# A change to a kernel

A Trainium2 kernel in raw Bass. Each change is traced through the code before it is run; then its result is given, and at the end why.

## The inputs

From the reference program:

~~~python
kernel_name = 'mk_gnn_ffn_d2_gnn_r8_3aae04'
~~~

The reference program's inputs, by name, type and shape:

~~~text
x: float32 [2500, 256]
src: int32 [40000]
dst: int32 [40000]
edge_type_8: int32 [40000]
L0_gnn_W1: float32 [8, 256, 256]
L0_gnn_self_w1: float32 [256, 256]
L0_gnn_b1: float32 [256]
L0_gnn_W2: float32 [8, 256, 256]
L0_gnn_self_w2: float32 [256, 256]
L0_gnn_b2: float32 [256]
L0_ffn_Wg: float32 [8, 256]
L0_ffn_bg: float32 [8]
L0_ffn_W1: float32 [8, 1024, 256]
L0_ffn_b1: float32 [8, 1024]
L0_ffn_W2: float32 [8, 256, 1024]
L0_ffn_b2: float32 [8, 256]
L1_gnn_W1: float32 [256, 256]
L1_gnn_b1: float32 [256]
L1_gnn_W2: float32 [256, 256]
L1_gnn_b2: float32 [256]
L1_gnn_W3: float32 [256, 128]
L1_gnn_b3: float32 [128]
L1_gnn_Wp: float32 [128, 256]
L1_gnn_bp: float32 [256]
L1_ffn_Wr: float32 [256, 8]
L1_ffn_br: float32 [8]
L1_ffn_ln_g: float32 [8, 256]
L1_ffn_ln_b: float32 [8, 256]
L1_ffn_W1: float32 [8, 256, 1024]
L1_ffn_b1: float32 [8, 1024]
L1_ffn_W2: float32 [8, 1024, 256]
L1_ffn_b2: float32 [8, 256]
~~~

## The kernel

This version passes the check below. Parts that the changes do not touch are left out, as marked.

~~~python
from collections import namedtuple
from contextlib import ExitStack, contextmanager
import concourse.bass as bass
from concourse import mybir
F32 = mybir.dt.float32
U32 = mybir.dt.uint32
F16 = mybir.dt.float16
F32R = mybir.dt.float32r
I32 = mybir.dt.int32
ALU = mybir.AluOpType
ACT = mybir.ActivationFunctionType
AX = mybir.AxisListType
P = 128
NODES = 2500
D = 256
KD = D // P
TILES = -(-NODES // P)
NPAD = TILES * P
# ... lines 19 to 23 left out
ECH = -(-ETILES // P)
ELASTCH = ETILES - (ECH - 1) * P
REL = 8
# ... lines 27 to 36 left out
NARROW = 32
NARROWS = NPAD // NARROW
PER = P // NARROW
# ... lines 40 to 46 left out
NODEW = (0, KD * D, 2 * KD * D, 2 * KD * D + KD * D // 2, 2 * KD * D + KD * D // 2 + D)
ACCW = D + 1
E = 8
H = 1024
# ... lines 51 to 56 left out
W1E = KD * H
UNITW = KD * H
W2E = HC * D
WE = W1E + W2E
RING = E // 2
UNITS = 2 * (E - RING) * 2
# ... lines 63 to 66 left out
RELW = KD * (REL + 1) * D
SCRATCH = 4 * D + H
SLOTCOLS = max(HOTROWS * GROUP * P, 2 * H + 2 * D)
# ... lines 70 to 76 left out
    def __init__(self, eng, sem, base=0):
        self.eng, self.sem, self.base, self.n = eng, sem, base, 0
# ... lines 79 to 84 left out
        self.sem, self.base = sem, 0
# ... lines 86 to 88 left out
class Program:
    def __init__(self, nc, a, out, ctx):
        self.nc, self.a, self.out = nc, a, out
        def sb(name, shape, dt=F32):
            return ctx.enter_context(nc.sbuf_tensor(name, shape, dt))
        self.x = sb("x_all", [P, TILES * D])
        self.acc = sb("acc", [P, TILES * ACCW])
        self.wsmall = sb("w_small", [P, KD * D])
        self.wgate = sb("w_gate", [P, KD * E])
# ... lines 98 to 128 left out
        self.added = [Count(ctx.enter_context(nc.semaphore(f"added_to_rows{s}"))) for s in range(2)]
# ... lines 130 to 135 left out
        self.tab_rel = dram("tab_rel", [NPAD * REL, D])
# ... lines 137 to 140 left out
        self.split_weights = dram("split_weights", [UNITS // 2, P, 2 * WE])
# ... lines 142 to 151 left out
    def scoped(self, ctx, name, cols):
        self.scopes += 1
        return ctx.enter_context(self.nc.sbuf_tensor(f"{name}_{self.scopes}", [P, cols], F32))
    @contextmanager
    def relational_memory(self):
        with ExitStack() as ctx:
            halves = self.scoped(ctx, "relation_halves", 2 * RELW + 4 * D)
            self.relw = [halves[:, k * RELW:(k + 1) * RELW] for k in range(2)]
            self.row_halves = [[halves[:, 2 * RELW + (s * 2 + k) * D:2 * RELW + (s * 2 + k + 1) * D].bitcast(F32R) for k in range(2)]
# ... lines 161 to 164 left out
            self.raw = rest[:, RINGROWS * ACCW:RINGROWS * ACCW + RELW]
            self.rest = rest[:, RINGROWS * ACCW + RELW:]
            self.units = [self.rest[:, k * 2 * UNITW:(k + 1) * 2 * UNITW] for k in range(2)]
            self.count_work = self.rest[:, 4 * UNITW:4 * UNITW + COUNTWORK]
            yield
    @contextmanager
    def ring_memory(self):
        with ExitStack() as ctx:
            self.big = self.scoped(ctx, "ring", RING * 2 * WE)
            high = [self.big[:, e * 2 * WE:e * 2 * WE + WE] for e in range(RING)]
            self.rows = high[RING - 1][:, 0:RINGROWS * D]
            self.units = high[0:2]
            self.count_work = high[2][:, 0:COUNTWORK]
# ... lines 178 to 194 left out
    def working(self):
        with ExitStack() as ctx:
# ... lines 197 to 199 left out
            self.onehots = slots[:, 0:HOTROWS * GROUP * P]
            sc = self.scratch
            self.low_sum = [sc[:, (4 + s) * D:(5 + s) * D] for s in range(2)]
            self.third_bias, self.bias_turned = sc[:, 6 * D:6 * D + D // 2], sc[:, 6 * D + D // 2:6 * D + D // 2 + 2 * KD + 1]
            yield
    def acc_tile(self, i, width=D):
        return self.acc[:, bass.ds(i * ACCW, width)]
    def x_tile(self, i):
        return self.x[:, bass.ds(i * D, D)]
    def run(self):
        a = self.a
        with self.relational_memory(), self.working():
# ... lines 212 to 224 stand in the diff
                self.mixture(0)
            self.experts(0, self.xsum)
        with self.working(), self.count_memory():
            self.statistics(second=True)
            self.transform(self.prep_norm, self.node_groups(0), self.tab_node, halves=True, keep=True)
            for layer in range(3):
                self.node_layer(layer)
        with self.ring_memory():
            with self.working():
                self.mixture(1)
            self.experts(1, self.out)
    def mixture(self, m):
        self.statistics(residual=m == 0, fetch=self.first_experts(1) if m else None)
        self.transform(self.prep_norm, self.gate_groups(), self.tab_node, kept=True, fetch=self.store_x((self.xsum, self.out)[m]),
                       experts=m)
# ... lines 240 to 274 left out
    def edge_layout(self, fetch):
        nc, a = self.nc, self.a
        W = ECH * P
        with ExitStack() as ctx:
# ... lines 279 to 281 left out
            raw, whole, part = at[0:3], at[3], at[4]
# ... lines 283 to 291 left out
            first, n, groups, base4, end4, valid4, shift, weight, of_bucket = (sc[0:TILES, 6 * ECH + k:6 * ECH + k + 1] for k in range(9))
# ... lines 293 to 300 left out
            (fetched, high_ready, x_loaded, padded, loaded, link, numbered, compared, bounded, counted, based, spread_ready, spread,
             keys_ready, turned, chosen, placed, ranked, done) = sem(
                "fetched", "high_ready", "x_loaded", "padded", "loaded", "link", "numbered", "compared", "bounded", "counted", "based",
                "spread_ready", "spread", "keys_ready", "turned", "chosen", "placed", "ranked", "done")
            @block.gpsimd
            def _(pool):
                for r, fill in zip(raw, (NPAD - 1, 0, 0)):
# ... lines 308 to 311 left out
            def _(act):
                act.wait_ge(fetched, 16 * (KD + 1))
                self.high_weights(act, high_ready)
            @block.sync
            def _(sp):
                sp.wait_ge(padded, 3)
                for r, name in zip(raw, names):
# ... lines 319 to 325 left out
                n = fetch(sp, fetched)
                sp.wait_ge(x_loaded, 16 * self.fetch_x(sp, x_loaded))
                sp.wait_ge(fetched, 16 * n)
            @block.vector
            def _(dve):
# ... lines 331 to 333 left out
                v.tensor_single_scalar(whole, raw[0], 7, ALU.arith_shift_right)
                step(v.tensor_single_scalar(part, raw[0], 5, ALU.arith_shift_right))
# ... lines 336 to 350 left out
                v.tensor_copy(dstf, raw[0])
                v.tensor_copy(srcf, raw[1])
                step(v.tensor_copy(g0, raw[2]))
                v.scalar_tensor_tensor(out=g0, in0=srcf, scalar=float(REL), in1=g0, op0=ALU.mult, op1=ALU.add)
                step(v.tensor_single_scalar(whole, raw[1], 7, ALU.arith_shift_right))
# ... lines 356 to 361 left out
                step(v.tensor_tensor(n, ps[0][0:TILES, 0:1], first, ALU.subtract))
                step(v.tensor_single_scalar(groups_int, n, float(GROUP - 1), ALU.add))
                step(v.tensor_single_scalar(groups_int, groups_int, 2, ALU.arith_shift_right))
                v.tensor_copy(groups, groups_int).then_inc(counted, 1)
                dve.wait_ge(based, 1)
                step(v.tensor_single_scalar(base4, ps[2][0:TILES, 0:1], float(GROUP), ALU.mult))
                v.scalar_tensor_tensor(out=end4, in0=groups, scalar=float(GROUP), in1=base4, op0=ALU.mult, op1=ALU.add)
                v.tensor_tensor(valid4, n, base4, ALU.add)
                v.scalar_tensor_tensor(out=shift, in0=first, scalar=1.0, in1=base4, op0=ALU.add, op1=ALU.subtract)
# ... lines 371 to 406 left out
                step(v.tensor_tensor(spans, ps[4][0:1, 0:NARROWS], firsts, ALU.subtract))
# ... lines 408 to 410 left out
            def _(pe):
# ... lines 412 to 421 left out
                t.matmul(ps[2][0:TILES, 0:1], self.tri[0:TILES, 0:TILES], groups, start=True, stop=True).then_inc(based, 1)
# ... lines 423 to 446 left out
    def small(self, to, of, rows=KD, bias=None, bias_to=None):
        def fetch(sp, loaded):
            sp.dma_start(to.rearrange("p (k o) -> p k o", k=rows), of.rearrange("(k p) o -> p k o", p=P)).then_inc(loaded, 16)
            if bias is not None:
                row = self.bias[:, 0:bias.shape[0]] if bias_to is None else bias_to
                sp.dma_start(row, self.spread(bias)).then_inc(loaded, 16)
            return 1 + (bias is not None)
        return fetch
    def relational(self, of, self_of, bias=None):
        to, own = self.raw[:, 0:KD * REL * D], self.raw[:, KD * REL * D:RELW]
        to, of = to.rearrange("p (k r o) -> p k r o", k=KD, r=REL), of.rearrange("r (k p) o -> p k r o", p=P)
        def fetch(sp, loaded):
            for k in range(KD):
# ... lines 460 to 462 left out
            return KD + self.small(own, self_of, bias=bias)(sp, loaded)
        return fetch
    def high_weights(self, act, ready):
        self.nc.scalar.activation(self.relw[0].bitcast(F32R), self.raw, ACT.Copy).then_inc(ready, 1)
    def low_weights(self, eng, engine, ready):
        eng.wait_ge(ready, 1)
        engine.tensor_tensor(self.relw[1].bitcast(F32R), self.raw, self.relw[0].bitcast(F32R), ALU.subtract)
# ... lines 470 to 473 left out
    def statistics(self, residual=False, second=False, fetch=None):
        nc = self.nc
        x3 = self.x[:, :].rearrange("p (t d) -> p t d", d=D)
        with self.stage_block() as (block, sem):
            link, variance, rooted, first_in, fetched, node_high = sem("link", "variance", "rooted", "first_in", "fetched", "node_high")
# ... lines 479 to 481 left out
            def _(sp):
                if fetch is not None:
                    fetch(sp)
                if not second:
                    return
                a, raw = self.a, self.node_raw
                self.small(raw[:, NODEW[0]:NODEW[1]], a["L1_gnn_W1"])(sp, first_in)
# ... lines 489 to 491 left out
                n = self.small(raw[:, NODEW[1]:NODEW[2]], a["L1_gnn_W2"], bias=a["L1_gnn_b1"])(sp, fetched)
                n += self.small(raw[:, NODEW[2]:NODEW[3]], a["L1_gnn_W3"], bias=a["L1_gnn_b2"], bias_to=self.wsmall[:, 0:D])(sp, fetched)
                n += self.small(raw[:, NODEW[3]:NODEW[4]], a["L1_gnn_Wp"], rows=1, bias=a["L1_gnn_b3"], bias_to=self.third_bias)(sp, fetched)
                n += self.gate_weights(a["L1_ffn_Wr"], a["L1_gnn_bp"], self.wsmall[:, D:2 * D])(sp, fetched)
                sp.dma_start(self.bias_turned, a["L1_gnn_bT"]).then_inc(fetched, 16)
                sp.wait_ge(fetched, 16 * (n + 1))
            @block.gpsimd
            def _(pool):
                if not second:
                    return
                for k, part in enumerate((slice(0, NODEW[1]), slice(NODEW[1], NODEW[4]))):
                    pool.wait_ge(node_high, k + 1)
                    nc.gpsimd.tensor_tensor(self.node_split[1][:, part], self.node_raw[:, part], self.node_split[0][:, part], ALU.subtract)
# ... lines 505 to 523 left out
            def _(act):
                if second:
                    act.wait_ge(first_in, 16)
                    nc.scalar.activation(self.node_split[0][:, 0:NODEW[1]], self.node_raw[:, 0:NODEW[1]], ACT.Copy).then_inc(node_high, 1)
                self.root(act, variance, rooted)
                if second:
                    act.wait_ge(fetched, 16 * 9)
                    nc.scalar.activation(self.node_split[0][:, NODEW[1]:], self.node_raw[:, NODEW[1]:], ACT.Copy).then_inc(node_high, 1)
# ... lines 532 to 544 left out
    def normed(self, to, i):
        return self.nc.vector.tensor_scalar(to, self.x_tile(i), self.mv[:, bass.ds(i * 2, 1)], self.rstd[:, bass.ds(i, 1)],
                                            ALU.subtract, ALU.mult)
    def prep_norm(self, i, s):
        return self.normed(self.hn[s][:, :], i)
    def prep_sum(self, i, s):
        return self.nc.vector.tensor_tensor(self.hn[s][:, :], self.acc_tile(i), self.bias[:, :], ALU.add)
    def prep_scaled(self, layer):
        bias, width = self.node_bias(layer), self.node_width(layer)
        def prep(i, s):
            return self.nc.vector.scalar_tensor_tensor(out=self.hn[s][:, 0:width], in0=self.acc_tile(i, width), scalar=self.dinv[:, bass.ds(i, 1)],
                                                       in1=bias[:, 0:width], op0=ALU.mult, op1=ALU.add)
        return prep
    def node_width(self, layer):
        return (D, D, D // 2)[layer]
    def node_bias(self, layer):
        return (self.bias, self.wsmall, self.third_bias)[layer]
# ... lines 562 to 569 left out
    def relation_groups(self):
        def self_term(ps, i, s):
            return self.nc.scalar.activation(self.acc_tile(i), ps, ACT.Copy)
        def relations(g):
            def put(ps, i, s):
                return self.nc.scalar.activation(self.stage[s][:, g * 512:(g + 1) * 512], ps, ACT.Copy)
            return put
        def weights(at, n):
            return [w[:, at:at + n].bitcast(F32R) for w in self.relw]
        groups = [([weights((KD * REL + k) * D, D) for k in range(KD)], D, self_term)]
        for g in range(REL * D // 512):
            groups.append(([weights(k * REL * D + g * 512, 512) for k in range(KD)], 512, relations(g)))
        return groups
# ... lines 583 to 587 left out
    def project_groups(self):
        def put(ps, i, s):
            return self.nc.scalar.activation(self.acc_tile(i), ps, ACT.Copy)
        return [(self.node_weights(3), D, put)]
    def gate_groups(self):
        def put(ps, i, s):
            return self.nc.scalar.activation(self.scratch[:, bass.ds(i * E, E)], ps, ACT.Copy)
        return [([self.wgate[:, k * E:(k + 1) * E] for k in range(KD)], E, put)]
    def transform(self, *what, x_bias=None, **how):
        nc = self.nc
        with self.stage_block() as (block, sem):
            program = self.transformation(sem, *what, **how)
            @block.vector
            def _(dve):
                program.vector(dve)
            @block.gpsimd
            def _(pool):
                if x_bias is not None:
                    x3 = self.x[:, :].rearrange("p (t d) -> p t d", d=D)
                    nc.gpsimd.tensor_tensor(x3, x3, x_bias.rearrange("p (t d) -> p t d", t=1).broadcast_to([P, TILES, D]), ALU.add)
                program.gpsimd(pool)
            @block.tensor
            def _(pe):
                program.tensor(pe)
            @block.scalar
            def _(act):
                program.scalar(act)
# ... lines 615 to 621 stand in the diff
        staged = table is self.tab_rel
        deep = 2 if ng == 1 else 1
        psT = self.ps[0:2]
        rows_ready, turned, hT_ready, high_ready, rows_kept, fetched, weights_high = sem(
            "rows_ready", "turned", "hT_ready", "high_ready", "rows_kept", "fetched", "weights_high")
# ... lines 627 to 632 stand in the diff
            v = nc.vector
            def ready(i):
                if kept and i >= 2:
                    dve.wait_ge(rows_kept, i - 1)
                prep(i, i % 2).then_inc(rows_ready, 1)
            def take(i):
                dve.wait_ge(turned, i + 1)
                if i >= 2:
                    dve.wait_ge(bank_full[ng - 1], i - 1)
                p = psT[i % 2][:, 0:chunks * P]
                if halves:
                    high, low = (r[:, 0:chunks * P] for r in self.row_halves[i % 2])
                    if relu:
                        v.tensor_single_scalar(high, p, 0.0, ALU.max).then_inc(high_ready, 1)
                    else:
                        v.tensor_copy(high, p).then_inc(high_ready, 1)
                    dve.wait_ge(high_ready, i + 1)
                    if relu:
                        v.scalar_tensor_tensor(out=low, in0=p, scalar=0.0, in1=high, op0=ALU.max, op1=ALU.subtract).then_inc(hT_ready, 1)
                    else:
                        v.tensor_tensor(low, p, high, ALU.subtract).then_inc(hT_ready, 1)
                elif relu:
                    v.tensor_single_scalar(self.hT[i % 2][:, 0:chunks * P], p, 0.0, ALU.max).then_inc(hT_ready, 1)
                else:
                    v.tensor_copy(self.hT[i % 2][:, 0:chunks * P], p).then_inc(hT_ready, 1)
            def low_piece(n):
                if n < pieces:
                    dve.wait_ge(weights_high, n + 1)
                    v.tensor_tensor(self.low_of(n).bitcast(F32R), self.low_of(n), self.high_of(n), ALU.subtract)
            ready(0)
            for i in range(TILES):
                if i + 1 < TILES:
                    ready(i + 1)
# ... lines 666 to 671 stand in the diff
            for i in range(TILES):
                high, low = (self.node_tile(0, i)[:, k * width:(k + 1) * width] for k in range(2))
                pool.wait_ge(bank_free[0], i + 1)
                nc.gpsimd.tensor_tensor(low, self.acc_tile(i, width), high, ALU.subtract)
        def tensor(pe):
            def turn(i):
                pe.wait_ge(rows_ready, i + 1)
                for k in range(chunks):
                    last = nc.tensor.transpose(psT[i % 2][:, k * P:(k + 1) * P], self.hn[i % 2][:, k * P:(k + 1) * P], self.ident[:, :])
                last.then_inc(turned, 1)
            def multiply(i):
                pe.wait_ge(hT_ready, i + 1)
                for g, (w, n, _) in enumerate(groups):
                    if i >= deep:
                        pe.wait_ge(bank_free[g], i + 1 - deep)
                    for k in range(chunks):
                        for left, right in ((0, 0), (0, 1), (1, 0)) if halves else ((0, 0),):
                            lhs = self.row_halves[i % 2][left] if halves else self.hT[i % 2]
                            last = nc.tensor.matmul(bank(g, i, n), lhs[:, k * P:(k + 1) * P], w[k][right] if halves else w[k],
                                                    start=(k == 0 and left == right), stop=(k == chunks - 1 and (left == 1 or not halves)))
                    last.then_inc(bank_full[g], 1)
            turn(0)
            for i in range(TILES):
                if i + 1 < TILES:
# ... lines 696 to 701 stand in the diff
                if kept:
                    act.wait_ge(rows_ready, i + 1)
                    nc.scalar.activation(self.acc_tile(i), self.hn[i % 2][:, :], ACT.Copy).then_inc(rows_kept, 1)
                for g, (_, n, put) in enumerate(groups):
                    if staged and g == 1 and i >= 2:
                        act.wait_ge(stored[i % 2], i // 2 * 16)
                    act.wait_ge(bank_full[g], i + 1)
                    last = put(bank(g, i, n), i, i % 2)
                    if keep:
                        last = nc.scalar.activation(self.node_tile(0, i)[:, 0:n], bank(g, i, n), ACT.Identity, scale=self.dinv[:, i:i + 1])
# ... lines 712 to 717 stand in the diff
                sp.wait_ge(fetched, 16 * fetches)
            if table is None:
                return
            if kept:
                for s in range(2):
                    sp.wait_ge(rows_kept, TILES // 2 * (s + 1))
                    t = s * (TILES // 2)
                    sp.dma_start(table[t * P:(t + TILES // 2) * P, :].rearrange("(t p) d -> p t d", p=P),
                                 self.acc[:, t * ACCW:(t + TILES // 2) * ACCW].rearrange("p (t w) -> p t w", w=ACCW)[:, :, 0:D]).then_inc(stored[s], 16)
                for s in range(2):
                    sp.wait_ge(stored[s], 16)
                return
            for i in range(TILES):
                for g in range(ng):
                    sp.wait_ge(bank_free[g], i + 1)
                if staged:
                    rows = table[i * P * REL:(i + 1) * P * REL, :].rearrange("(p r) d -> p (r d)", r=REL)
                    sp.dma_start(rows, self.stage[i % 2]).then_inc(stored[i % 2], 16)
                else:
                    sp.dma_start(table[i * P:(i + 1) * P, :], self.acc_tile(i, width)).then_inc(stored[i % 2], 16)
            for s in range(2):
                sp.wait_ge(stored[s], TILES // 2 * 16)
        return Programs(vector, gpsimd, tensor, scalar, sync, bank_free[0])
    def aggregate(self, table, gidx, width, fetch, split, count=False):
        nc = self.nc
# ... lines 743 to 754 stand in the diff
            strips = [work[:, WINDOW * P + KEYS // 2 + k * (NPAD // 2):WINDOW * P + KEYS // 2 + (k + 1) * (NPAD // 2)].bitcast(F16) for k in range(2)]
            pair_hots = [self.scratch[:, k * KEYS // 2:(k + 1) * KEYS // 2].bitcast(F16) for k in range(HOTS)]
# ... lines 757 to 763 stand in the diff
                g.base += 16 * len(range(s, ETILES, RINGROWS))
            @block.sync
            def _(sp):
                def land(t):
                    sp.wait_ge(gathered[t % RINGROWS], before[t % RINGROWS] + 16 * (t // RINGROWS + 1))
                    sp.sem_inc(landed, 1 if t < ETILES - 1 else GROUP)
                def consume(m):
                    end = sp.value_load(self.last_group[0:1, m:m + 1], min_val=1, max_val=GROUPS)
                    sp.wait_ge(summed, end)
                    sp.sem_inc(consumed, 1)
                    for t in range(m * GROUP + AHEAD, min((m + 1) * GROUP + AHEAD, ETILES)):
                        land(t)
                batches = iter(range(BATCHES))
                def pace():
                    for _ in range(PACE):
                        consume(next(batches))
                for t in range(AHEAD):
                    land(t)
                self.pace = pace
                n = fetch(sp, fetched)
                self.pace = lambda: None
                for m in batches:
                    consume(m)
                if n > 0:
# ... lines 788 to 801 stand in the diff
                    if q == 0 and b >= 2:
                        act.wait_ge(strip_stored[b % 2], 16 * (b // 2))
                    for g in range(2):
                        to = strips[b % 2][:, g * (NPAD // 2):(g + 1) * (NPAD // 2)].rearrange("p (g c) -> p g c", c=P)
                        nc.scalar.activation(to[:, :, q * NARROW:(q + 1) * NARROW],
                                             self.ps[BANKS + k % 2 * 2 + g][:, 0:half].rearrange("p (g c) -> p g c", c=NARROW),
                                             ACT.Copy).then_inc(bank_out, 1)
# ... lines 809 to 826 stand in the diff
                for t in range(ETILES):
                    s = t % RINGROWS
                    if t >= RINGROWS and t % GROUP == 0:
                        pool.wait_ge(consumed, (t - RINGROWS) // GROUP + 1)
                    nc.gpsimd.indirect_dma_start(rows[:, s * wide:s * wide + width], None, table,
                                                 bass.IndirectOffsetOnAxis(ap=gidx[:, t:t + 1], axis=0)).then_inc(gathered[s], 16)
            @block.vector
            def _(dve):
                cols = self.iota[:, 0:P].rearrange("p (s c) -> p s c", s=1).broadcast_to([P, GROUP, P])
                def onehots(g):
                    if g >= HOTROWS:
                        dve.wait_ge(summed, g - HOTROWS + 1)
                    h = g % HOTROWS
                    to = self.onehots[:, h * GROUP * P:(h + 1) * GROUP * P].rearrange("p (s c) -> p s c", s=GROUP)
                    dst = self.rel[:, g * GROUP:(g + 1) * GROUP].rearrange("p (s c) -> p s c", c=1).broadcast_to([P, GROUP, P])
                    nc.vector.tensor_tensor(to, cols, dst, ALU.is_equal).then_inc(onehot_ready, 1)
                def add(g):
                    at = dve.value_load(self.bucket[0:1, g:g + 1], min_val=0, max_val=(TILES - 1) * ACCW)
                    to = self.acc[:, bass.ds(at, wide)]
                    dve.wait_ge(summed, g + 1)
# ... lines 847 to 858 stand in the diff
                    if k >= 2:
                        dve.wait_ge(count_full, (k - 1) * WINDOW)
                    low = self.src_low[:, bass.ds(at, WINDOW)].rearrange("p (s c) -> p s c", c=1).broadcast_to([P, WINDOW, P])
                    v.tensor_tensor(src_hots[k % 2].rearrange("p (s c) -> p s c", s=WINDOW), places_low, low, ALU.is_equal).then_inc(src_hot, 1)
                    for j in range(WINDOW):
                        if k:
                            dve.wait_ge(count_full, (k - 1) * WINDOW + j + 1)
                        v.tensor_scalar(pair_hots[j], places, base[:, n:n + 1], self.key[:, bass.ds(at + j, 1)],
                                        ALU.add, ALU.is_equal).then_inc(pair_hot, 1)
                if count:
                    nc.vector.memset(rows.rearrange("p (s w) -> p s w", w=wide)[:, :, width:wide], 1.0).then_inc(ones_set, 1)
                for g in range(HOTROWS - 1):
                    onehots(g)
                nc.vector.tensor_copy(places[:, 0:half], self.iota[:, 0:half])
                nc.vector.tensor_single_scalar(places[:, half:KEYS], self.iota[:, 0:half], float(half), ALU.add)
                nc.vector.tensor_single_scalar(base, self.iota[:, 0:NARROWS], float(KEYSTEP), ALU.mult).then_inc(places_ready, 1)
                places_low = self.iota[:, 0:P].rearrange("p (s c) -> p s c", s=1).broadcast_to([P, WINDOW, P])
                dve.wait_ge(places_ready, 1)
                count_hots(0)
                for g in range(GROUPS):
                    if g + HOTROWS - 1 < GROUPS:
                        onehots(g + HOTROWS - 1)
# ... lines 881 to 888 stand in the diff
                    pe.wait_ge(src_hot, k + 1)
                    if k >= 2:
                        pe.wait_ge(bank_out, 2 * (k - 1))
                    for j in range(WINDOW):
                        pe.wait_ge(pair_hot, k * WINDOW + j + 1)
                        for h in range(2):
                            last = nc.tensor.matmul(self.ps[BANKS + k % 2 * 2 + h][:, 0:half], src_hots[k % 2][:, j * P:(j + 1) * P],
                                                    pair_hots[j][:, h * half:(h + 1) * half], start=(j == 0), stop=(j == WINDOW - 1))
                        last.then_inc(count_full, 1)
                if count:
                    pe.wait_ge(ones_set, 1)
                for g in range(GROUPS):
                    first = pe.value_load(self.first_tile[0:1, g:g + 1], min_val=0, max_val=ETILES - 1)
                    pe.wait_ge(onehot_ready, g + 1)
                    if g >= BANKS:
                        pe.wait_ge(added, g - BANKS + 1)
                    pe.wait_ge(landed, first + GROUP)
# ... lines 906 to 910 left out
                    last.then_inc(summed, 1)
                    if g % 2 == 1 and g // 2 < narrows:
                        count_products(g // 2)
    def gathering(self, sem, table, width):
        nc = self.nc
        gidx, rows = self.gidx[1], self.rows
        onehot_ready, landed, consumed, summed, added = sem("onehot_ready", "landed", "consumed", "summed", "added")
        gathered, before = [g.sem for g in self.regathered], [g.base for g in self.regathered]
        for s, g in enumerate(self.regathered):
            g.base += 16 * len(range(s, ETILES, RINGROWS))
        def sync(sp):
            def land(t):
                sp.wait_ge(gathered[t % RINGROWS], before[t % RINGROWS] + 16 * (t // RINGROWS + 1))
                sp.sem_inc(landed, 1 if t < ETILES - 1 else GROUP)
            for t in range(AHEAD):
                land(t)
            for m in range(BATCHES):
                end = sp.value_load(self.last_group[0:1, m:m + 1], min_val=1, max_val=GROUPS)
                sp.wait_ge(summed, end)
                sp.sem_inc(consumed, 1)
                for t in range(m * GROUP + AHEAD, min((m + 1) * GROUP + AHEAD, ETILES)):
                    land(t)
        def gpsimd(pool):
            for t in range(ETILES):
                s = t % RINGROWS
                if t >= RINGROWS and t % GROUP == 0:
                    pool.wait_ge(consumed, (t - RINGROWS) // GROUP + 1)
                nc.gpsimd.indirect_dma_start(rows[:, s * width:(s + 1) * width], None, table,
                                             bass.IndirectOffsetOnAxis(ap=gidx[:, t:t + 1], axis=0)).then_inc(gathered[s], 16)
        def vector(dve):
            cols = self.iota[:, 0:P].rearrange("p (s c) -> p s c", s=1).broadcast_to([P, GROUP, P])
            def onehots(g):
                if g >= HOTROWS:
                    dve.wait_ge(summed, g - HOTROWS + 1)
# ... lines 945 to 947 left out
                nc.vector.tensor_tensor(to, cols, dst, ALU.is_equal).then_inc(onehot_ready, 1)
            for g in range(HOTROWS - 1):
                onehots(g)
            for g in range(GROUPS):
# ... lines 952 to 955 left out
                dve.wait_ge(summed, g + 1)
                if g:
                    dve.wait_ge(added, g)
                nc.vector.tensor_tensor(to, to, self.ps[g % BANKS][:, 0:width], ALU.add).then_inc(added, 1)
            dve.wait_ge(added, GROUPS)
        def tensor(pe):
            for g in range(GROUPS):
                first = pe.value_load(self.first_tile[0:1, g:g + 1], min_val=0, max_val=ETILES - 1)
                pe.wait_ge(onehot_ready, g + 1)
                if g >= BANKS:
                    pe.wait_ge(added, g - BANKS + 1)
                pe.wait_ge(landed, first + GROUP)
# ... lines 968 to 972 left out
                last.then_inc(summed, 1)
        return Programs(vector, gpsimd, tensor, None, sync, None)
    def node_layer(self, layer):
# ... lines 976 to 979 left out
        chunks = width // P
        weights = self.node_weights(layer + 1)
        groups = self.project_groups() if final else self.node_groups(layer + 1)
        psD, psT, psM = self.ps[0:2], self.ps[2:4], self.ps[4:6]
        half = NPAD // 2
        bias = [self.bias_turned[:, 2 * layer + k:2 * layer + k + 1] for k in range(chunks)]
        x3 = self.x[:, :].rearrange("p (t d) -> p t d", d=D)
        with self.stage_block() as (block, sem):
            gather = self.gathering(sem, self.node_table(layer), width)
            move = self.transformation(sem, self.prep_scaled(layer), groups, None if final else self.node_table(layer + 1), relu=True,
                                       chunks=chunks, halves=True)
# ... lines 991 to 1007 left out
            def _(pool):
                if layer == 1:
                    x_bias = self.wsmall[:, D:2 * D].rearrange("p (t d) -> p t d", t=1).broadcast_to([P, TILES, D])
                    nc.gpsimd.tensor_tensor(x3, x3, x_bias, ALU.add)
# ... lines 1012 to 1014 left out
            def _(act):
                def block_first(b):
# ... lines 1017 to 1019 left out
                    nc.scalar.activation(self.blocks[b % 2][:, 0:half], self.strips[b % STRIPS][:, 0:half], ACT.Copy).then_inc(blocks_first, 1)
# ... lines 1021 to 1026 left out
                def turned_high(b):
                    act.wait_ge(whole_ready, chunks * (b + 1))
                    if b >= 2:
                        act.wait_ge(moved, b - 1)
                    nc.scalar.activation(self.row_halves[b % 2][0][:, 0:width], self.hT[b % 2][:, 0:width], ACT.Copy).then_inc(high_ready, 1)
# ... lines 1032 to 1050 left out
            def _(dve):
                v = nc.vector
                def block_last(b):
# ... lines 1054 to 1056 left out
                    v.tensor_copy(self.blocks[b % 2][:, half:NPAD], self.strips[b % STRIPS][:, half:NPAD]).then_inc(blocks_last, 1)
# ... lines 1058 to 1063 left out
                def turned_low(b):
                    dve.wait_ge(rows_turned, b + 1)
                    whole, (high, low) = self.hT[b % 2], self.row_halves[b % 2]
                    if b >= 2:
                        dve.wait_ge(turned_ready, b - 1)
                    for k in range(chunks):
# ... lines 1070 to 1072 left out
                    v.tensor_tensor(low[:, 0:width], whole[:, 0:width], high[:, 0:width], ALU.subtract).then_inc(turned_ready, 1)
                def next_low(b):
# ... lines 1075 to 1080 left out
                    high, low = (self.node_tile(layer + 1, b)[:, k * wide:(k + 1) * wide] for k in range(2))
                    v.scalar_tensor_tensor(out=low, in0=psM[b % 2][:, 0:wide], scalar=self.dinv[:, b:b + 1], in1=high,
                                           op0=ALU.mult, op1=ALU.subtract).then_inc(row_done, 1)
# ... lines 1084 to 1101 left out
            def _(pe):
# ... lines 1103 to 1116 left out
                def turn(b):
                    pe.wait_ge(rows_ready, b + 1)
                    if b >= 2:
                        pe.wait_ge(whole_ready, chunks * (b - 1))
                    for k in range(chunks):
                        last = nc.tensor.transpose(psT[b % 2][:, k * P:(k + 1) * P], self.hn[b % 2][:, k * P:(k + 1) * P], self.ident[:, :])
                    last.then_inc(rows_turned, 1)
                def multiply(b):
# ... lines 1125 to 1127 left out
                    for k in range(chunks):
                        for left, right in ((0, 0), (0, 1), (1, 0)):
                            last = nc.tensor.matmul(psM[b % 2][:, 0:wide], self.row_halves[b % 2][left][:, k * P:(k + 1) * P], weights[k][right],
                                                    start=(k == 0 and left == right), stop=(k == chunks - 1 and left == 1))
# ... lines 1132 to 1165 left out
    def high(self, slot, n=WE):
# ... lines 1167 to 1169 left out
    def high_of(self, n):
        at = n % (WE // PIECE) * PIECE
        return self.high(n // (WE // PIECE))[:, at:at + PIECE]
# ... lines 1173 to 1175 left out
    def fetch_expert(self, eng, m, e, loaded):
        a, pre, to = self.a, f"L{m}_ffn_", self.low(e % RING)
        self.pace()
        eng.dma_start(to[:, 0:W1E].rearrange("p (k h) -> p k h", k=KD), a[pre + "W1t"][e].rearrange("(k p) h -> p k h", p=P)).then_inc(loaded, 16)
        self.pace()
        eng.dma_start(to[:, W1E:WE].rearrange("p (c d) -> p c d", c=HC), a[pre + "W2t"][e].rearrange("(c p) d -> p c d", p=P)).then_inc(loaded, 16)
    def first_experts(self, m):
        def fetch(eng, _=None):
# ... lines 1184 to 1186 left out
        return fetch
    def route(self, m):
# ... lines 1189 to 1203 left out
        half = TILES // 2
# ... lines 1205 to 1210 left out
        lows = [self.slots[:, u * half * P:(u + 1) * half * P] for u in range(2)]
        with self.stage_block() as (block, sem):
# ... lines 1213 to 1230 left out
            def _(dve):
# ... lines 1232 to 1241 left out
                if m == 1:
                    step(v.tensor_reduce(m1, g3(L), AX.X, ALU.max))
                    v.tensor_tensor(g3(L), g3(L), over(m1), ALU.subtract).then_inc(to_exp, 1)
# ... lines 1245 to 1253 left out
                if m == 0:
                    v.tensor_tensor(t1, m2, m1, ALU.subtract).then_inc(to_exp, 1)
# ... lines 1256 to 1267 left out
                while d < TILES:
                    step(v.tensor_copy(b[:, 0:d * E], a[:, 0:d * E]))
                    step(v.tensor_tensor(b[:, d * E:n], a[:, d * E:n], a[:, 0:n - d * E], ALU.add))
                    a, b, d = b, (sb_ if b is sa else sa), 2 * d
                step(v.tensor_tensor(excl, a, tot, ALU.subtract))
# ... lines 1273 to 1276 left out
                while d < E:
                    step(v.tensor_copy(b[:, 0:d], a[:, 0:d]))
                    step(v.tensor_tensor(b[:, d:E], a[:, d:E], a[:, 0:E - d], ALU.add))
                    a, b, d = b, (eb if b is ea else ea), 2 * d
                step(v.tensor_tensor(ts, a, nt, ALU.subtract))
# ... lines 1282 to 1287 left out
                over_lows = self.iota[:, 0:P].rearrange("p (o c) -> p o c", o=1).broadcast_to([P, half, P])
                eqh3 = eqh.rearrange("p (t c) -> p t c", c=MTILES)
                for k, (oh, w) in enumerate(((oh1, w1), (oh2, w2))):
# ... lines 1291 to 1300 left out
                    for u in range(2):
                        if k:
                            dve.wait_ge(unit_done, u + 1)
                        v.tensor_tensor(lows[u].rearrange("p (t c) -> p t c", c=P), over_lows, wide(lo[:, u * half:(u + 1) * half], P),
# ... lines 1305 to 1319 left out
            def _(pe):
# ... lines 1321 to 1323 left out
                for k in range(TOPK):
                    for u in range(2):
                        pe.wait_ge(low_ready, k * 2 + u + 1)
                        for t in range(half):
                            tile = u * half + t
# ... lines 1329 to 1332 left out
    def experts(self, m, to):
# ... lines 1334 to 1337 left out
        with ExitStack() as memory, self.stage_block() as (block, sem):
            halves = self.scoped(memory, "halves", SLOTCOLS)
            hT_high, hT_low = (halves[:, k * H:(k + 1) * H].bitcast(F32R) for k in range(2))
            xT_high, xT_low = (halves[:, 2 * H + k * D:2 * H + (k + 1) * D].bitcast(F32R) for k in range(2))
# ... lines 1342 to 1346 left out
            lng, lnb = (self.hn[0][:, k * E * KD:(k + 1) * E * KD] for k in range(2))
            x_in, x_before = [g.sem for g in self.gathered[0:2]], [g.base for g in self.gathered[0:2]]
            added, added_before = [g.sem for g in self.added], [g.base for g in self.added]
            for g in self.gathered[0:2] + self.added:
# ... lines 1351 to 1358 left out
            def weights(slot, half, at, n):
                return self.big[:, bass.ds(slot * (2 * WE) + (half * WE + at), n)].bitcast(F32R)
            @block.sync
            def _(sp):
# ... lines 1363 to 1370 left out
                for e in range(RING, E):
# ... lines 1372 to 1375 left out
                    sp.dma_start(self.big[:, slot:slot + 2 * WE], self.split_weights[m * (E - RING) + e - RING]).then_inc(refilled, 16)
# ... lines 1377 to 1380 left out
            def _(pool):
# ... lines 1382 to 1386 left out
                def scatter(i):
                    pool.wait_ge(y_ready, i + 1)
                    if i:
                        pool.wait_ge(added[(i - 1) % 2], added_before[(i - 1) % 2] + 16 * ((i - 1) // 2 + 1))
                    nc.gpsimd.indirect_dma_start(to, bass.IndirectOffsetOnAxis(ap=self.place[:, i:i + 1], axis=0),
                                                 yout[i % 2], None, compute_op=ALU.add).then_inc(added[i % 2], 16)
# ... lines 1393 to 1398 left out
                for s in range(2):
                    pool.wait_ge(added[s], added_before[s] + 16 * (MTILES // 2))
            @block.tensor
            def _(pe):
                def turn_x(j, s):
                    pe.wait_ge(x_in[s], j * 16 + (x_before[s] + 16))
                    for k in range(KD):
# ... lines 1406 to 1412 left out
                def up(i, e):
# ... lines 1414 to 1418 left out
                    for b in range(HB):
                        for k in range(KD):
                            last = products(psH[b][:, :], [x[:, k * P:(k + 1) * P] for x in (xT_high, xT_low)], slot,
                                            k * H + b * 512, 512, k == 0, k == KD - 1)
# ... lines 1423 to 1460 left out
            def _(dve):
                def take_x(i):
# ... lines 1463 to 1466 left out
                    if affine:
                        for k in range(KD):
                            nc.vector.tensor_scalar(xT[:, k * P:(k + 1) * P], psX[:, k * P:(k + 1) * P], lng[:, bass.ds(e * KD + k, 1)],
                                                    lnb[:, bass.ds(e * KD + k, 1)], ALU.mult, ALU.add).then_inc(x_step, 1)
# ... lines 1471 to 1475 left out
                    nc.vector.tensor_tensor(xT_low, whole, xT_high, ALU.subtract).then_inc(xT_ready, 1)
                def take_low(i):
                    for b in range(2):
                        dve.wait_ge(g_ready, i * 2 + (b + 1))
                        nc.vector.tensor_tensor(hT_low[:, b * 512:(b + 1) * 512], hT[:, b * 512:(b + 1) * 512],
                                                hT_high[:, b * 512:(b + 1) * 512], ALU.subtract).then_inc(hT_ready, 1)
# ... lines 1482 to 1522 left out
            def _(act):
# ... lines 1524 to 1531 left out
                def scale_y(i, j, s):
                    act.wait_ge(y_summed, i + 2)
                    if later(j):
                        act.sem_inc(self.gate, 1)
                        act.wait_ge(added[s], j * 16 + added_before[s])
                    nc.scalar.activation(yout[s], ysum[s], ACT.Copy, scale=self.wslot[:, bass.ds(i, 1)]).then_inc(y_ready, 1)
# ... lines 1538 to 1549 left out
def kernel(**inputs):
# ... lines 1551 to 1566 left out
    for k, name in (("g", "L1_ffn_ln_g"), ("b", "L1_ffn_ln_b")):
        arrays[f"L1_ffn_ln{k}T"] = given[name].reshape(E, KD, P).transpose(2, 0, 1).reshape(P, E * KD)
    units = []
    for m in range(2):
        for e in range(RING, E):
            units.append(arrays[f"L{m}_ffn_W1t"][e].reshape(KD, P, H).transpose(1, 0, 2).reshape(P, UNITW))
            units.append(arrays[f"L{m}_ffn_W2t"][e].reshape(HC, P, D).transpose(1, 0, 2).reshape(P, UNITW))
    arrays["ffn_units"] = np.stack(units)
# ... lines 1575 to 1581 left out
~~~

## The check

Each version is built for the chip and then run in the instruction-level simulator with its race detector on. The run must end, and the outputs must be finite and agree with the reference within bounds. A version can fail by a data race, a semaphore race, a deadlock, NaN or inf, wrong values, a read of memory that it has not written, or a refusal by the build. The simulator fills memory that was never written with NaN and refuses most reads of bytes that still belong to an earlier tile.

## Change 1, to the kernel above

~~~diff
--- before.py
+++ after.py
@@ -212,13 +212,13 @@
             self.constants()
             self.edge_layout(self.relational(a["L0_gnn_W1"], a["L0_gnn_self_w1"]))
             self.statistics()
-            self.transform(self.prep_norm, self.relation_groups(), self.tab_rel, halves=True)
+            self.transform(self.prep_norm, self.relation_groups(), self.tab_rel, halves=True, split=0)
             self.aggregate(self.tab_rel, self.gidx[0], D,
                            self.both(self.relational(a["L0_gnn_W2"], a["L0_gnn_self_w2"], bias=a["L0_gnn_b1"]),
                                      self.gate_weights(a["L0_ffn_WgT"], a["L0_gnn_b2"], self.wsmall[:, 0:D])),
                            0, count=True)
             self.degrees()
-            self.transform(self.prep_sum, self.relation_groups(), self.tab_rel, relu=True, halves=True, x_bias=self.wsmall[:, 0:D])
+            self.transform(self.prep_sum, self.relation_groups(), self.tab_rel, relu=True, halves=True, split=1, x_bias=self.wsmall[:, 0:D])
         with self.ring_memory():
             with self.working():
                 self.aggregate(self.tab_rel, self.gidx[0], D, self.first_experts(0), 1)
@@ -615,7 +615,7 @@
             @block.sync
             def _(sp):
                 program.sync(sp)
-    def transformation(self, sem, prep, groups, table, relu=False, chunks=KD, halves=False, kept=False, fetch=None, experts=None, keep=False):
+    def transformation(self, sem, prep, groups, table, relu=False, chunks=KD, halves=False, kept=False, fetch=None, experts=None, keep=False, split=None):
         nc = self.nc
         ng = len(groups)
         width = groups[-1][1]
@@ -627,6 +627,11 @@
         stored = [sem(f"stored{s}") for s in range(2)]
         bank_full, bank_free = ([sem(f"{n}{g}") for g in range(ng)] for n in ("bank_full", "bank_free"))
         pieces = RING * WE // PIECE
+        per_split = UNITS // 2
+        if split is not None:
+            unit_in, unit_stored = ([sem(f"{n}{s}") for s in range(2)] for n in ("unit_in", "unit_stored"))
+            unit_high, unit_low = sem("unit_high", "unit_low")
+            raw, half = ([self.units[k][:, u * UNITW:(u + 1) * UNITW] for u in range(2)] for k in range(2))
         def bank(g, i, n):
             return self.ps[2 + (g if ng > 1 else i % 2)][:, 0:n]
         def vector(dve):
@@ -666,6 +671,10 @@
                 take(i)
                 if experts is not None and i:
                     low_piece(i - 1)
+                if split is not None and i % 2 == 0 and 2 <= i < 2 * per_split + 2:
+                    u = i // 2 - 1
+                    dve.wait_ge(unit_high, u + 1)
+                    v.tensor_tensor(raw[u % 2].bitcast(F32R), raw[u % 2], half[u % 2].bitcast(F32R), ALU.subtract).then_inc(unit_low, 1)
         def gpsimd(pool):
             if not keep:
                 return
@@ -696,6 +705,28 @@
                     turn(i + 1)
                 multiply(i)
         def scalar(act):
+            def load_unit(u):
+                act.dma_start(raw[u % 2], self.a["ffn_units"][split * per_split + u]).then_inc(unit_in[u % 2], 16)
+            def store_unit(u):
+                s, w = u % 2, split * per_split + u
+                act.wait_ge(unit_low, u + 1)
+                to = self.split_weights[w // 2].rearrange("p (h w c) -> p h w c", h=2, w=2)[:, :, w % 2, :]
+                act.dma_start(to[:, 0, :], half[s]).then_inc(unit_stored[s], 16)
+                act.dma_start(to[:, 1, :], raw[s]).then_inc(unit_stored[s], 16)
+            def unit_step(i):
+                u = i // 2
+                if i % 2 == 1:
+                    if 0 <= u - 1 < per_split:
+                        store_unit(u - 1)
+                    if u < per_split:
+                        act.wait_ge(unit_in[u % 2], 16 * (u // 2 + 1))
+                        nc.scalar.activation(half[u % 2].bitcast(F32R), raw[u % 2], ACT.Copy).then_inc(unit_high, 1)
+                elif 2 <= u < per_split:
+                    act.wait_ge(unit_stored[u % 2], 32 * (u // 2))
+                    load_unit(u)
+            if split is not None:
+                for u in range(2):
+                    load_unit(u)
             if experts is not None:
                 act.wait_ge(self.experts_loaded, 16 * 2 * RING * (experts + 1))
             for i in range(TILES):
@@ -712,6 +743,11 @@
                     last.then_inc(bank_free[g], 1)
                 if experts is not None and i < pieces:
                     nc.scalar.activation(self.high_of(i), self.low_of(i), ACT.Copy).then_inc(weights_high, 1)
+                if split is not None:
+                    unit_step(i)
+            if split is not None:
+                for s in range(2):
+                    act.wait_ge(unit_stored[s], 32 * (per_split // 2))
         def sync(sp):
             fetches = fetch(sp, fetched) if fetch is not None else 0
             if fetches:
@@ -743,12 +779,10 @@
         wide = width + 1 if count else width
         rows = self.rows
         with self.stage_block() as (block, sem):
-            onehot_ready, landed, consumed, summed, added, ones_set, fetched, unit_high, unit_low = sem(
-                "onehot_ready", "landed", "consumed", "summed", "added", "ones_set", "fetched",
-                "unit_high", "unit_low")
+            onehot_ready, landed, consumed, summed, added, ones_set, fetched = sem(
+                "onehot_ready", "landed", "consumed", "summed", "added", "ones_set", "fetched")
             places_ready, src_hot, pair_hot, count_full, bank_out = sem("places_ready", "src_hot", "pair_hot", "count_full", "bank_out")
-            unit_in, unit_stored, strip_stored = ([sem(f"{n}{s}") for s in range(2)] for n in ("unit_in", "unit_stored", "strip_stored"))
-            raw, high = ([self.units[k][:, u * UNITW:(u + 1) * UNITW] for u in range(2)] for k in range(2))
+            strip_stored = [sem(f"strip_stored{s}") for s in range(2)]
             work = self.count_work
             src_hots = [work[:, k * WINDOW * P // 2:(k + 1) * WINDOW * P // 2].bitcast(F16) for k in range(2)]
             places = work[:, WINDOW * P:WINDOW * P + KEYS // 2].bitcast(F16)
@@ -757,7 +791,6 @@
             base = self.scratch[:, HOTS * KEYS // 2:HOTS * KEYS // 2 + NARROWS]
             half = KEYS // 2
             narrows = NARROWS // 2
-            per_split = UNITS // 2
             gathers = self.gathered
             gathered, before = [g.sem for g in gathers], [g.base for g in gathers]
             for s, g in enumerate(gathers):
@@ -788,14 +821,6 @@
                     sp.wait_ge(fetched, 16 * n)
             @block.scalar
             def _(act):
-                def load_unit(u):
-                    act.dma_start(raw[u % 2], self.a["ffn_units"][split * per_split + u]).then_inc(unit_in[u % 2], 16)
-                def store_unit(u):
-                    s, w = u % 2, split * per_split + u
-                    act.wait_ge(unit_low, u + 1)
-                    to = self.split_weights[w // 2].rearrange("p (h w c) -> p h w c", h=2, w=2)[:, :, w % 2, :]
-                    act.dma_start(to[:, 0, :], high[s]).then_inc(unit_stored[s], 16)
-                    act.dma_start(to[:, 1, :], raw[s]).then_inc(unit_stored[s], 16)
                 def take_counts(k):
                     b, q = k // PER, k % PER
                     act.wait_ge(count_full, (k + 1) * WINDOW)
@@ -809,18 +834,9 @@
                     if q == PER - 1:
                         act.wait_ge(bank_out, 2 * (k + 1))
                         act.dma_start(self.tab_counts[split * narrows // PER + b], strips[b % 2]).then_inc(strip_stored[b % 2], 16)
-                for u in range(2):
-                    load_unit(u)
                 for k in range(narrows):
                     take_counts(k)
-                    if k % PER == PER - 1 and k // PER < per_split:
-                        u = k // PER
-                        store_unit(u)
-                        if u + 2 < per_split:
-                            act.wait_ge(unit_stored[u % 2], 32 * (u // 2 + 1))
-                            load_unit(u + 2)
                 for s in range(2):
-                    act.wait_ge(unit_stored[s], 32 * (per_split // 2))
                     act.wait_ge(strip_stored[s], 16 * (narrows // PER // 2))
             @block.gpsimd
             def _(pool):
@@ -847,12 +863,6 @@
                     if g:
                         dve.wait_ge(added, g)
                     nc.vector.tensor_tensor(to, to, self.ps[g % BANKS][:, 0:wide], ALU.add).then_inc(added, 1)
-                def split_unit(u):
-                    s = u % 2
-                    dve.wait_ge(unit_in[s], u // 2 * 16 + 16)
-                    nc.vector.tensor_copy(high[s].bitcast(F32R), raw[s]).then_inc(unit_high, 1)
-                    dve.wait_ge(unit_high, u + 1)
-                    nc.vector.tensor_tensor(raw[s].bitcast(F32R), raw[s], high[s].bitcast(F32R), ALU.subtract).then_inc(unit_low, 1)
                 def count_hots(k):
                     v, n = nc.vector, split * narrows + k
                     at = dve.value_load(self.window[0:1, n:n + 1], min_val=0, max_val=ETILES - WINDOW)
@@ -881,8 +891,6 @@
                     add(g)
                     if g % 2 == 1 and g // 2 + 1 < narrows:
                         count_hots(g // 2 + 1)
-                    if g % 8 == 7 and g // 8 < per_split:
-                        split_unit(g // 8)
             @block.tensor
             def _(pe):
                 def count_products(k):
~~~

### Trace

1. Hunks in order.
 - `run`: both relational `transform` calls gain `split=0` or `split=1`. The two `aggregate` calls are unchanged, so the second split moves from `ring_memory` into `relational_memory`.
 - `transformation` signature: new keyword `split=None`.
 - Set-up: `per_split`, semaphores `unit_in0/1`, `unit_stored0/1`, `unit_high`, `unit_low`, and views `raw`, `half` of `self.units`.
 - `vector`: on some even tiles, a wait on `unit_high` and an in-place subtract on `raw`.
 - `scalar`: `load_unit`, `store_unit`, `unit_step`, two opening loads, one step per tile, closing waits.
 - `aggregate`: the unit semaphores, views, loads, stores and DVE `split_unit` are removed; `strip_stored` stays.

2. Numbers. `TILES` = 20, `KD` = 2, `E` = 8, `RING` = 4, and `UNITW = KD * H` = 2048. `UNITS = 2 * (E - RING) * 2` = 16, so `per_split` = 8. Split 0 covers units 0..7 and split 1 covers 8..15, which is mixture 0 and mixture 1 in the order `units` is built. `split_weights` has 8 rows. `w // 2` gives 0..3, then 4..7, matching the reader's `m * (E - RING) + e - RING`.

3. Views. `raw, half = ([self.units[k][:, u * UNITW:(u + 1) * UNITW] ...] for k in range(2))` gives `raw` from `units[0]` and `half` from `units[1]`, two slots each, on `rest` columns 0..8191. The names are set only when `split` is given, and every use sits behind that test or in functions called behind it. The calls with `split=None` never touch them. `**how` carries the keyword through.

4. ACT by hand. At the start, units 0 and 1 load into slots 0 and 1.
 - i = 0: u = 0, no branch.
 - i = 1: u = 0; no store; wait `unit_in[0]` >= 16; copy into `half[0]`; `unit_high` = 1.
 - i = 2: u = 1; `2 <= u` is false.
 - i = 3: `store_unit(0)` waits `unit_low` >= 1 and issues two stores; wait `unit_in[1]` >= 16; `unit_high` = 2.
 - i = 4: wait `unit_stored[0]` >= 32, load unit 2.
 - i = 5: store 1, wait `unit_in[0]` >= 32, copy unit 2.
 - i = 14: u = 7; wait `unit_stored[1]` >= 96, load unit 7.
 - i = 15: store 6, wait `unit_in[1]` >= 64, copy unit 7; `unit_high` = 8.
 - i = 16: u = 8, nothing. i = 17: store 7. i = 19: u - 1 = 8, nothing.

 Closing waits are 32 * 4 = 128 per slot; four units of two stores each give 128. Exact.

5. DVE by hand. `i % 2 == 0 and 2 <= i < 18` gives i = 2, 4, ..., 16 and u = 0..7, hence 8 subtracts and `unit_low` = 8. Each wait `unit_high >= u + 1` is met by the copy on ACT tile 2u + 1.

6. Can the two engines lock? DVE at i = 2u + 2 holds until ACT finishes tile 2u + 1. That tile needs `bank_full[g] >= 2u + 2`, from `multiply(2u + 1)`, which needs `hT_ready` from `take(2u + 1)`, already issued by DVE. PE calls `turn(2u + 2)` before that multiply; it needs `ready(2u + 2)`, issued before `take(2u + 1)`. The store at ACT tile 2u + 1 waits `unit_low >= u`, incremented by DVE at i = 2u, earlier than `take(2u + 1)`. For u = 0 no store is due. Tile 17's store waits for 8, given at DVE i = 16 after ACT tile 15. The `stored[i % 2]` wait depends on SP, which depends on `bank_free` of a tile two back. The `unit_stored` wait depends only on issued DMAs. No cycle appears.

7. Is `raw` read too early by DVE, which no longer waits on `unit_in`? ACT waits `unit_in`, copies, then increments `unit_high` on completion, and DVE waits that. The load therefore precedes the subtract through ACT, as in `low_weights`, where DVE waits only `ready`. The in-place write also follows the ACT read of `raw` by the same increment.

8. Is a slot overwritten too early? Loading unit 2 into `raw[0]` follows `unit_stored[0] >= 32`. Only unit 0's two stores have incremented it by then, so 32 needs all of both; the Trainium skill's DMA page warns that partial sums from two transfers on one semaphore prove nothing, but this is the full sum. The copy of unit 2 into `half[0]` comes later on ACT (i = 5), so the store of `half[0]` has been read, and DVE's read of it ended before `unit_low` = 1. The same holds at u = 7 with 96, units 1, 3, 5.

9. Is a store issued before its data exists? `half` is written by ACT itself, and issue order would not prove completion. `store_unit` waits `unit_low >= u + 1`, which DVE raises only after `unit_high`, raised on the copy's completion. Closed for both `half` and `raw`.

10. Can increments of one semaphore mix? On `unit_in[s]` the next load of a slot is issued only after ACT has waited for the previous one, so one is in flight. On `unit_stored[s]` the next pair comes after the 32-multiple wait. Every wait has one set of increments.

11. Operand legality. The activation is SBUF to SBUF, F32 in and F32R out with `ACT.Copy`, the form `high_weights` uses. The DVE subtract is the removed one unchanged. Rounding moves from DVE to ACT; any residue goes into the low half, so the sum high + low stays close. DMA on the ACT queue copies F32 to the same DRAM layout as before.

12. Does any other tenant use columns 0..8191 of `rest` during a transform? The transform writes `self.hn`, `self.acc`, `self.stage`, `row_halves` and `hT`, and with `x_bias` also `self.x`; weights are `relw`. `row_halves` and `relw` lie in `halves`, a separate tensor. `self.raw` ends where `self.rest` begins. `count_work` starts at `4 * UNITW`. The definition of `self.stage` is left out, so its place is not printed; no shown line puts it in `self.rest`. `edge_layout`'s scratch is an earlier stage; `stage_block`'s own code is left out.

13. Removed lines in `aggregate`. With them go waits on `unit_in`, `unit_high`, `unit_low`, `unit_stored`. Did any guard something else? `take_counts` has its own `count_full`, `bank_out`, `strip_stored` waits; `onehots` waits `summed`; `add` waits `summed` and `added`; `count_hots` waits `count_full`. The printed remainder uses none of `raw`, `high`, `per_split`. `half = KEYS // 2` stays. Lines 906 to 910 are left out.

14. Is everything stored before reading? ACT's closing waits cover all 128 per slot in each transform, and `experts` runs in later stages. The second transform reuses slots drained by the first. Semaphore growth is six per such stage, and `aggregate` gives six back.

15. Forecast: no fault follows from the printed lines. The riskiest new access is the load of unit u over `raw[u % 2]`, closed by `act.wait_ge(unit_stored[u % 2], 32 * (u // 2))`. The residual doubt is the unprinted place of `self.stage`. A pass is expected.

Verdict before the run: it passes the check (chance of passing: 84 in 100).

### Result

The version passed the check. It also gave the right result on a Trainium2 chip.

## Why change 1 passed

A near version deadlocked:

~~~text
DeadlockException: Deadlock detected!
simulate(): machine quiescent with 13 timeline(s) still parked — deadlock:
  Core 0: ACT waits for an instruction of its own.
  The program has branches, so an instruction said to be still to come may never run.
  Core 0: ACT is stuck at I-1361 (Activation, kernel.py:720): set1_19 (Sem199) is 16 and must be >= 32. ACT I-1377 (DMACopy, kernel.py:709) would add 16, but comes 9 instructions after this wait, on the same engine; 22 more instructions would add to it.
[cut]
~~~

From that version to this one:

~~~diff
--- before.py
+++ after.py
@@ -716,12 +716,13 @@
             def unit_step(i):
                 u = i // 2
-                if i % 2 == 1 and u < per_split:
-                    act.wait_ge(unit_in[u % 2], 16 * (u // 2 + 1))
-                    nc.scalar.activation(half[u % 2].bitcast(F32R), raw[u % 2], ACT.Copy).then_inc(unit_high, 1)
-                elif i % 2 == 0 and 0 <= u - 2 < per_split:
-                    store_unit(u - 2)
-                    if u >= 3 and u - 1 < per_split:
-                        act.wait_ge(unit_stored[(u - 1) % 2], 32 * ((u - 3) // 2 + 1))
-                        load_unit(u - 1)
+                if i % 2 == 1:
+                    if 0 <= u - 1 < per_split:
+                        store_unit(u - 1)
+                    if u < per_split:
+                        act.wait_ge(unit_in[u % 2], 16 * (u // 2 + 1))
+                        nc.scalar.activation(half[u % 2].bitcast(F32R), raw[u % 2], ACT.Copy).then_inc(unit_high, 1)
+                elif 2 <= u < per_split:
+                    act.wait_ge(unit_stored[u % 2], 32 * (u // 2))
+                    load_unit(u)
             if split is not None:
                 for u in range(2):
~~~

The tightest spot is the slot turnover on ACT's in-order stream: the load of a unit must precede, on the same engine, the wait for it. Here `elif 2 <= u < per_split:` issues `load_unit(u)` on tile 2u, and the odd branch waits `unit_in[u % 2]` on tile 2u + 1. For unit 2 the load comes on tile 4, the wait for 32 on tile 5. The store it depends on, `store_unit(0)`, goes out on tile 3, and DVE has raised `unit_low` on its tile 2.

The near version loaded unit 2 only on tile 6: there `u >= 3` calls `load_unit(u - 1)`. Yet its tile 5 already waited `unit_in[0]` for `16 * (u // 2 + 1)` = 32, while only unit 0's load had added 16. The message shows this: ACT stuck with a semaphore at 16 needing 32, and the `DMACopy` adding 16 "comes 9 instructions after this wait, on the same engine". The semaphore is likely `unit_in0`. The rule, that an engine cannot pass its own unmet wait to reach the instruction that meets it, is in the message. Overwriting stays closed by `act.wait_ge(unit_stored[u % 2], 32 * (u // 2))`, whose full count the Trainium skill's DMA page requires.

The trace in hindsight. The forecast was right. Step 4 decided it: unit 2 is loaded at i = 4 and awaited at i = 5, the order the near version reversed. Step 6 closed the cross-engine cycles, and steps 7 to 10 the data order and mixed increments. Step 12 slips in one harmless detail: with `halves=True`, `take` writes `row_halves` and never `hT`.

Step 15 named the overwrite of `raw[u % 2]` as the riskiest access; the near run shows that the load's place before its own wait was at least as fragile. Steps 12 and 13 touch left-out lines: the place of `self.stage`, `stage_block`, and part of `aggregate`. The simulator pass shows no clash there under the race detector, and the correct chip result is a separate confirmation.

To carry over. When loads into two alternating slots are spread over the steps of one engine's loop, write out for each unit the step that issues its load and the step that waits for it, on that engine, and check that the load comes first.
